# A change to a kernel

A Trainium2 kernel in raw Bass. Each change is traced through the code before it is run; then its result is given, and at the end why.

## The inputs

From the reference program:

~~~python
kernel_name = 'mk_xattn_seq_d1_seqx_r8_ac7d20'
_drawn_inputs = setup_inputs
def setup_inputs(seed: int=0):
    np.random.seed(seed)
    _w = jnp.asarray
    def _rec_inputs():
        import jax
        import jax.numpy as jnp
        _rk = jax.random.key(seed)
        x = -0.0002928 + 1 * jax.random.normal(jax.random.fold_in(_rk, 1), (16, 64, 256), jnp.float32)
        _lenS = 64 - jax.random.randint(jax.random.fold_in(_rk, 7), (16,), 0, max(1, 64 // 4) + 1, jnp.int32)
        _lenS2 = 64 - jax.random.randint(jax.random.fold_in(_rk, 8), (16,), 0, max(1, 64 // 4) + 1, jnp.int32)
        _ctx_2048P = jax.random.normal(jax.random.fold_in(_rk, 11), (16, 16, 256), jnp.float32)
        _ctx_2048c = jax.random.dirichlet(jax.random.fold_in(_rk, 511), 0.3 * jnp.ones((16,), jnp.float32), (16, 64))
        _ctx_2048t = jnp.einsum('bsk,bkd->bsd', _ctx_2048c, _ctx_2048P)
        _ctx_2048t = _ctx_2048t * jax.lax.rsqrt(jnp.mean(jnp.square(_ctx_2048t)) + 1e-12) * 0.953939
        ctx_2048 = -1.39393e-06 + 0.999914 * (_ctx_2048t + 0.3 * jax.random.normal(jax.random.fold_in(_rk, 611), (16, 64, 256), jnp.float32))
        return (x, ctx_2048)
    x, ctx_2048 = _rec_inputs()
    def _L0_xattn_setup():
        import jax, jax.numpy as jnp
        import numpy as np
        N, C, S, S2, H, CTX = (4, 64, 256, 256, 8, 64)
        EPS = 1e-05
        key = jax.random.key(seed)
        ks = jax.random.split(key, 6)
        sd = lambda fan: 1.0 / np.sqrt(fan)
        return {'input': jax.random.normal(ks[0], (N, C, S), jnp.float32), 'context': jax.random.normal(ks[1], (N, CTX, S2), jnp.float32), 'gamma': jnp.ones((C,), jnp.float32), 'beta': jnp.zeros((C,), jnp.float32), 'Wq': jax.random.normal(ks[2], (C * H, C), jnp.float32) * sd(C), 'bq': jnp.zeros((C * H,), jnp.float32), 'Wkv': jax.random.normal(ks[3], (C * H * 2, CTX), jnp.float32) * sd(CTX), 'bkv': jnp.zeros((C * H * 2,), jnp.float32), 'Wo': jax.random.normal(ks[4], (C, C * H), jnp.float32) * sd(C * H), 'bo': jnp.zeros((C,), jnp.float32)}
    _L0_xattn_all = _L0_xattn_setup()
    _L0_xattn_in = {k: v for k, v in _L0_xattn_all.items() if k in ('gamma', 'beta', 'Wq', 'bq', 'Wkv', 'bkv', 'Wo', 'bo')}
    del _L0_xattn_all
    return {'x': x, 'ctx_2048': ctx_2048, 'L0_xattn_gamma': _L0_xattn_in['gamma'], 'L0_xattn_beta': _L0_xattn_in['beta'], 'L0_xattn_Wq': _L0_xattn_in['Wq'], 'L0_xattn_bq': _L0_xattn_in['bq'], 'L0_xattn_Wkv': _L0_xattn_in['Wkv'], 'L0_xattn_bkv': _L0_xattn_in['bkv'], 'L0_xattn_Wo': _L0_xattn_in['Wo'], 'L0_xattn_bo': _L0_xattn_in['bo']}
def setup_inputs(seed=0):
    import zlib
    import numpy as np
    out = dict(_drawn_inputs(seed))
    spreads = {'L0_xattn_gamma': (1.0, 0.2),
     'L0_xattn_beta': (0.0, 0.1),
     'L0_xattn_bq': (0.0, 0.1),
     'L0_xattn_bkv': (0.0, 0.1),
     'L0_xattn_bo': (0.0, 0.1)}
    factors = {}
    for name, (base, spread) in spreads.items():
        noise = np.random.default_rng([zlib.crc32(name.encode()), seed]).standard_normal(out[name].shape)
        drawn = base * np.exp(spread * noise) if base else spread * noise
        out[name] = jnp.asarray(drawn.astype(out[name].dtype))
    for name, factor in factors.items():
        out[name] = (out[name] * factor).astype(out[name].dtype)
    return out
~~~

## The kernel

This version passes the check below. Parts that the changes do not touch are left out, as marked.

~~~python
import concourse.bass as bass
import concourse.mybir as mybir
from concourse.alu_op_type import AluOpType as ALU
from contextlib import ExitStack
N, C, S, H = 16, 64, 256, 8
P = 128
KT = S // P
PAIRS = H // 2
EPS = 1e-5
DIRECT = 2
T_EARLY = 6
T_AHEAD, MAX_AHEAD, AV_BEHIND = 14, 12, 3
CHUNK = 4
PIECES = ((0, 1), (1, 2), (2, 4), (4, 8), (8, 12), (12, 16))
U_TOP = 16384.0
U_W = C + 2
W_V, W_O, W_BV = 0, H * C, 2 * H * C
W_BO = W_BV + H
W_GAMMA, W_BETA = W_BO + 1, W_BO + 2
W_COLS = W_BETA + 1
def xattn_program(nc, x_in, x_tiles_in, ctx_in, ctx_flat_in, wq_in, wk_in, w_in, out):
    fp32, fp32r, fp16 = mybir.dt.float32, mybir.dt.float32r, mybir.dt.float16
    ACT = mybir.ActivationFunctionType
    X = mybir.AxisListType.X
    stack = ExitStack()
    with stack:
        def sb(name, shape, dt):
            return stack.enter_context(nc.sbuf_tensor(name, shape, dt))
        def ps(name, shape):
            return stack.enter_context(nc.psum_tensor(name, shape, fp32))
        def sem(name):
            return stack.enter_context(nc.semaphore(name))
# ... lines 33 to 53 left out
        b_sb = p_full[:, 0, :]
# ... lines 55 to 60 left out
        ctx_spread = z_n[:].rearrange("p q t k -> p (q t k)")
        z_4 = sb("z_4", [P, KT, 4 * C], fp32)
        z_2 = sb("z_2", [P, KT, 2 * C], fp32)
        z_1 = sb("z_1", [P, KT, C], fp32)
# ... lines 65 to 79 left out
        tops = sb("tops", [P, 2], fp32)
# ... lines 81 to 90 left out
        Z_W = C + 1
        dma_xt = [sem(f"dma_xt{c}") for c in range(N // CHUNK)]
        dma_x = [sem(f"dma_x{g}") for g in range(2)]
        dma_qk, dma_w, dma_flat = sem("dma_qk"), sem("dma_w"), sem("dma_flat")
        dma_c = [sem(f"dma_c{c}") for c in range(N // CHUNK)]
        pool_const, pool_a0, pool_u1 = sem("pool_const"), sem("pool_a0"), sem("pool_u1")
        pool_xn, dve_ones = sem("pool_xn"), sem("dve_ones")
        pool_c_hi, pool_c_lo, pool_xb = sem("pool_c_hi"), sem("pool_c_lo"), sem("pool_xb")
        dve_step = sem("dve_step")
        dve_stats, dve_q, dve_var, dve_xn, dve_xlo = sem("dve_stats"), sem("dve_q"), sem("dve_var"), sem("dve_xn"), sem("dve_xlo")
        dve_tops, dve_bound, dve_scale, dve_bo, dve_uscale, pool_b, dve_alo = sem("dve_tops"), sem("dve_bound"), sem("dve_scale"), sem("dve_bo"), sem("dve_uscale"), sem("pool_b"), sem("dve_alo")
        act_table, act_root, act_ahi, act_xhi, act_b = sem("act_table"), sem("act_root"), sem("act_ahi"), sem("act_xhi"), sem("act_b")
        pe_mean, pe_var, pe_a, pe_bw, pe_tops, pe_bound = sem("pe_mean"), sem("pe_var"), sem("pe_a"), sem("pe_bw"), sem("pe_tops"), sem("pe_bound")
        dma_xseq = [sem(f"dma_xseq{b}") for b in range(2)]
        dma_cmax = [sem(f"dma_cmax{b}") for b in range(2)]
        dma_cseq = [sem(f"dma_cseq{b}") for b in range(2)]
        dma_negmax = [sem(f"dma_negmax{b}") for b in range(2)]
        dma_out = [sem(f"dma_out{b}") for b in range(2)]
        pe_t, pe_s1, pe_s2, pe_av = sem("pe_t"), sem("pe_s1"), sem("pe_s2"), sem("pe_av")
        pe_u, pe_mt, pe_y = sem("pe_u"), sem("pe_mt"), sem("pe_y")
        act_thi, act_phi, act_p = sem("act_thi"), sem("act_phi"), sem("act_p")
        dve_tlo, dve_max, dve_inv, dve_zn = sem("dve_tlo"), sem("dve_max"), sem("dve_inv"), sem("dve_zn")
        dve_ulo, dve_y = sem("dve_ulo"), sem("dve_y")
        act_uhi, act_mt = sem("act_uhi"), sem("act_mt")
        pool_plo, pool_z4, dve_z2, dve_z1 = sem("pool_plo"), sem("pool_z4"), sem("dve_z2"), sem("dve_z1")
        block = stack.enter_context(nc.Block())
        def need(eng, s, count):
            if not (isinstance(count, int) and count <= 0):
                eng.wait_ge(s, count)
        def at(n, h, shift):
            dn, head = divmod(h + shift, H)
            seq = n + dn
            if isinstance(seq, int) and not 0 <= seq < N:
                return None
            return seq, dn, head
        def peeled_step(n, h, at_n, at_h):
            return isinstance(n, int) and (n, h) == (at_n, at_h)
        def direct(m):
            return isinstance(m, int) and m < DIRECT
        def chunks_by(n, m):
            return N // CHUNK if n == FIRST - 1 else m // CHUNK + 1
        def pieces_by(n, m):
            return len(PIECES) if n == FIRST - 1 else next(p for p, (_, end) in enumerate(PIECES) if m < end) + 1
        def t_banks(turn):
            return 3 if isinstance(turn, int) and turn < T_EARLY else 1
        def t_bank(turn):
            return (ps_t[:], ps_z[:, 0], ps_z[:, 1])[turn % 3 if t_banks(turn) == 3 else 0]
        PREPARE_X = {(-1, 7): 3, (0, 5): 4, (1, 3): 5}
        FIRST, LAST = 2, 11
        def run(eng, step):
            for n in range(-3, FIRST):
                for h in range(H):
                    step(n, n // 2, n % 2, h)
            with eng.Fori(FIRST // 2, (LAST + 1) // 2) as pair:
                for par in range(2):
                    for h in range(H):
                        step(pair * 2 + par, pair, par, h)
            for n in range(LAST + 1, N + 2):
                for h in range(H):
                    step(n, n // 2, n % 2, h)
        def fills(half, par, dn):
            return half + (par + dn) // 2 + 1
        def chunk(c):
            return slice(c * CHUNK, (c + 1) * CHUNK)
        def load_ctx(eng, c):
            for part in range(2):
                eng.dma_start(ctx_raw[part * C:(part + 1) * C, chunk(c)], ctx_in[:, chunk(c), :]).then_inc(dma_c[c], 16)
        @block.sync
        def _(sp):
            for c in range(N // CHUNK):
                sp.dma_start(x_res[:, chunk(c), :], x_tiles_in[:, chunk(c), :]).then_inc(dma_xt[c], 16)
            sp.dma_start(x_raw[:, chunk(0), :], x_in[:, chunk(0), :]).then_inc(dma_x[0], 16)
            load_ctx(sp, 0)
            sp.dma_start(ctx_spread, ctx_flat_in).then_inc(dma_flat, 16)
            load_ctx(sp, 1)
            sp.dma_start(x_raw[:, CHUNK:N, :], x_in[:, CHUNK:N, :]).then_inc(dma_x[1], 16)
            for c in range(2, N // CHUNK):
                load_ctx(sp, c)
            x_from, x_to, c_from = x_all[:].bitcast(fp32), x_seq[:].bitcast(fp32), c_all[:].bitcast(fp32)
            c_to, c_max_to, rows_from = c_seq[:].bitcast(fp32), c_max[:].bitcast(fp32), neg_max_rows[:].bitcast(fp32)
            t_b_to = t_b[:].bitcast(fp32)
            def step(n, half, par, h):
                if h == 3 and (e := at(n, 0, -2 * H)):
                    m, dn, _ = e
                    need(sp, dve_y, m + 1)
                    sp.dma_start(out[:, bass.ds(m, 1), :], x_res[:, bass.ds(m, 1), :]).then_inc(dma_out[par], 16)
                if h == 1 and (e := at(n, 0, H)):
                    m, dn, _ = e
                    q = (par + dn) % 2
                    need(sp, pe_s2, (n - 1) * H + H)
                    if isinstance(n, int):
                        need(sp, pool_c_lo, chunks_by(n, m))
                    for slot, rows in ((0, P), (1, C)):
                        sp.dma_start(c_to[0:rows, q, slot:slot + 1, :], c_from[0:rows, bass.ds(m, 1), :]).then_inc(dma_cseq[q], 16)
                if h == 5 and (e := at(n, 0, 3 * H)) and not direct(e[0]):
                    m, dn, _ = e
                    q = (par + dn) % 2
                    need(sp, pe_t, (n + 1) * PAIRS + PAIRS)
                    need(sp, pe_s1, (n + 1) * H + H)
                    if isinstance(n, int):
                        need(sp, act_xhi, pieces_by(n, m))
                        need(sp, dve_xlo, pieces_by(n, m))
                        need(sp, pool_c_lo, chunks_by(n, m))
                    for slot, rows in ((0, P), (1, C)):
                        sp.dma_start(x_to[0:rows, q, slot:slot + 1, :], x_from[0:rows, bass.ds(m, 1), :]).then_inc(dma_xseq[q], 16)
                    sp.dma_start(c_max_to[:, q:q + 1, :], c_from[:, bass.ds(m, 1), :]).then_inc(dma_cmax[q], 16)
                if h == 6 and (e := at(n, 0, H)):
                    m, dn, _ = e
                    q = (par + dn) % 2
                    need(sp, act_mt, m + 1)
                    sp.dma_start(t_b_to[C:C + 1, q, :, :].rearrange("o h (t s) -> o (h t) s", t=KT),
                                 rows_from[:, q, :]).then_inc(dma_negmax[q], 16)
            run(sp, step)
            for b in range(2):
                sp.wait_ge(dma_out[b], 16 * (N // 2))
        @block.tensor
        def _(pe):
            mm = nc.tensor.matmul
            def products_a(bank):
                for h in range(bank * H // 2, (bank + 1) * H // 2):
                    col = h % (H // 2) * 2 * C
                    last = mm(ps_max[:, bank, col:col + 2 * C].rearrange("p (d c) -> p d c", d=2), wq_bq[:, h, :],
                              wk_sb[:, h:h + 1, :].broadcast_to([C, 2, C]), start=True, stop=True)
                last.then_inc(pe_a, 1)
            pe.wait_ge(dma_qk, 16 * 2)
            products_a(0)
            pe.wait_ge(pool_const, 4)
            pe.wait_ge(dve_stats, N)
            for a in range(2):
                last = mm(ps_m[:, a * N:(a + 1) * N], mean_w[:], stats[:, :, 1 + 3 * a], start=True, stop=True)
            last.then_inc(pe_mean, 1)
            products_a(1)
            pe.wait_ge(dve_q, 1)
            mm(ps_m[:, 64:64 + 2 * N], mean_w[:], dev2[:].rearrange("p n a -> p (n a)"), start=True, stop=True).then_inc(pe_var, 1)
            pe.wait_ge(dma_w, 16 * 2)
            for h in range(H):
                wo_h = w_sb[0:C, W_O + h * C:W_O + (h + 1) * C]
                for half in range(2):
                    rows = slice(half * C, (half + 1) * C)
                    mm(ps_sc[rows, 0, h * C:(h + 1) * C], w_sb[0:C, W_V + h * C:W_V + (h + 1) * C], wo_h, start=True, stop=True)
                    last = mm(ps_sc[rows, 1, 0:1], wo_h, w_sb[0:C, W_BV + h:W_BV + h + 1], start=(h == 0), stop=(h == H - 1))
            last.then_inc(pe_bw, 1)
            def step(n, half, par, h):
                if peeled_step(n, h, -2, 5):
                    pe.wait_ge(dve_tops, 2)
                    nc.tensor.transpose(ps_m[0:1, 0:P], tops[:, 0:1], ident[:])
                    nc.tensor.transpose(ps_m[0:1, P:2 * P], tops[:, 1:2], ident[:]).then_inc(pe_tops, 1)
                if peeled_step(n, h, -2, 7):
                    pe.wait_ge(dve_bound, 1)
                    mm(ps_m[:, S:S + 1], ones_row[:], u_bound[:], start=True, stop=True).then_inc(pe_bound, 1)
                if h % 2 == 0 and (e := at(n, h, T_AHEAD)):
                    m, dn, head = e
                    q, turn = (par + dn) % 2, m * PAIRS + head // 2
# ... lines 244 to 295 left out
                if e := at(n, h, -AV_BEHIND):
# ... lines 297 to 303 left out
                    for qt in range(KT):
                        qs = slice(qt * P, (qt + 1) * P)
                        z0 = (qt * 2 + head % 2) * Z_W
                        for kt in range(KT):
                            u_h, u_l = u_hi[:, q, kt, head, 0:Z_W], u_lo[:, q, kt, head, :]
                            mm(ps_z[:, bank, z0:z0 + Z_W], p_hi[:, buf, kt, qs], u_h, start=(kt == 0), stop=False)
                            mm(ps_z[:, bank, z0:z0 + C], p_hi[:, buf, kt, qs], u_l, start=False, stop=False)
                            last = mm(ps_z[:, bank, z0:z0 + Z_W], p_lo[:, buf, kt, qs], u_h, start=False, stop=(kt == KT - 1))
                    last.then_inc(pe_av, 1)
                if h == 1 and (e := at(n, 0, -2 * H)):
                    m, dn, _ = e
                    need(pe, dve_z1, m + 1)
                    if at(n, 0, 0):
                        need(pe, dve_ulo, 2 * (n + 1))
                    nc.tensor.transpose(ps_m[:, 0:P], z_1[:].rearrange("p t c -> p (t c)"), ident[:]).then_inc(pe_y, 1)
                if h in (3, 7) and (e := at(n, 0, H)):
                    m, dn, _ = e
                    q, kt = (par + dn) % 2, h // 4
                    keys = slice(kt * P, (kt + 1) * P)
                    if kt == 0:
                        need(pe, dma_cseq[q], 32 * fills(half, par, dn))
                        if isinstance(m, int) and m == 0:
                            need(pe, pool_b, 3)
                        need(pe, dve_y, n - 1)
                    else:
                        need(pe, act_mt, n + 2)
                    mm(ps_m[:], c_seq[:, q, 0, keys], b_w[:, 0, :], start=True, stop=False)
                    mm(ps_m[:], c_seq[0:C, q, 1, keys], b_w[0:C, 1, :], start=False, stop=True).then_inc(pe_u, 1)
                if h == 5 and (e := at(n, 0, H)):
                    m, dn, _ = e
                    need(pe, dve_max, (m + 1) * H)
                    need(pe, dve_ulo, 2 * m + 1)
                    nc.tensor.transpose(ps_m[0:H * KT, 0:P], neg_max[:, (par + dn) % 2, :, :].rearrange("p h t -> p (h t)"),
                                        ident[:]).then_inc(pe_mt, 1)
            run(pe, step)
        @block.scalar
        def _(act):
            act.dma_start(wq_bq, wq_in).then_inc(dma_qk, 16)
            act.dma_start(wk_sb, wk_in).then_inc(dma_qk, 16)
            act.dma_start(w_sb[0:C, :], w_in).then_inc(dma_w, 16)
            act.dma_start(w_sb[C:P, W_BO:W_COLS], w_in[:, W_BO:W_COLS]).then_inc(dma_w, 16)
            act.wait_ge(pool_const, 3)
            nc.scalar.activation(warm[:], ones_row[:, 0:1], ACT.Sqrt).then_inc(act_table, 1)
            def a_high(bank):
                def hi(to, rows):
                    nc.scalar.activation(to[:, bank * H // 2:(bank + 1) * H // 2, :].rearrange("p h c -> p (h c)"), ps_max[rows, bank, :],
                                         ACT.Copy, scale=C ** -0.5).then_inc(act_ahi, 1)
                act.wait_ge(pe_a, bank + 1)
                hi(a_hi[0:C], slice(0, C))
                hi(a_lo[C:C + 1], slice(C, C + 1))
                hi(a_hi[C:P], slice(0, C))
            def x_high(p):
                first, end = PIECES[p]
                if first < CHUNK:
                    act.wait_ge(dve_xn, end)
                else:
                    act.wait_ge(pool_xn, end - CHUNK)
                piece = xn[:, p % 2, 0:end - first, :]
                if first < DIRECT:
                    for slot in range(2):
                        last = nc.scalar.activation(x_seq[0:C, first:end, slot, :], piece, ACT.Copy)
                else:
                    last = nc.scalar.activation(x_all[0:C, first:end, :], piece, ACT.Copy)
                last.then_inc(act_xhi, 1)
            act.wait_ge(pool_a0, 1)
            a_high(0)
            act.wait_ge(dve_var, 1)
            nc.scalar.activation(root[:], var[:], ACT.Sqrt).then_inc(act_root, 1)
            a_high(1)
            act.wait_ge(act_table, 1)
            nc.scalar.activation(warm[:], ones_row[:, 0:1], ACT.Exp).then_inc(act_table, 1)
            x_high(0)
            x_high(1)
            act.wait_ge(pe_bw, 1)
            nc.scalar.activation(b_sb, ps_sc[:, 0, :], ACT.Copy).then_inc(act_b, 1)
            x_high(2)
            def step(n, half, par, h):
                if (p := PREPARE_X.get((n, h)) if isinstance(n, int) else None):
                    x_high(p)
                if h % 2 == 0 and (e := at(n, h, T_AHEAD)):
                    m, dn, head = e
                    need(act, pe_t, m * PAIRS + head // 2 + 1)
                    need(act, pe_s2, (m - 2) * H + head + 2)
                    nc.scalar.activation(t_a[:, (par + dn) % 2, head:head + 2, :].rearrange("p h s -> p (h s)"),
                                         t_bank(m * PAIRS + head // 2), ACT.Copy).then_inc(act_thi, 1)
                if e := at(n, h, 0):
                    m, dn, head = e
                    buf = head % 4
                    scores = ps_sc[:, head % 2, :]
                    need(act, pe_s2, m * H + head + 1)
                    need(act, pe_av, m * H + head - 3)
                    nc.scalar.activation(p_hi[:, buf, :, :].rearrange("p t s -> p (t s)"), scores, ACT.Exp).then_inc(act_phi, 1)
                    need(act, pool_plo, m * H + head - 1)
                    nc.scalar.activation(p_full[:, head % 2, :], scores, ACT.Exp).then_inc(act_p, 1)
                if h in (3, 7) and (e := at(n, 0, H)):
                    m, dn, _ = e
                    q, kt = (par + dn) % 2, h // 4
                    need(act, pe_u, 2 * m + kt + 1)
                    need(act, pe_av, (n - 1) * H + H)
                    if isinstance(m, int):
                        need(act, pool_u1, 1)
                    nc.scalar.activation(u_hi[:, q, kt, :, 0:C], ps_m[:].rearrange("p (h c) -> p h c", h=H), ACT.Copy).then_inc(act_uhi, 1)
                if h == 5 and (e := at(n, 0, H)):
                    m, dn, _ = e
                    q = (par + dn) % 2
                    need(act, pe_mt, m + 1)
                    need(act, dma_negmax[q], 16 * (fills(half, par, dn) - 1))
                    nc.scalar.activation(neg_max_rows[:, q, :], ps_m[0:H * KT, 0:P], ACT.Copy).then_inc(act_mt, 1)
            run(act, step)
        @block.gpsimd
        def _(pool):
            nc.gpsimd.memset(ident[:], 0.0).then_inc(pool_const, 1)
            nc.gpsimd.memset(mean_w[:], 1.0 / (2 * P)).then_inc(pool_const, 1)
            nc.gpsimd.memset(ones_row[:], 1.0).then_inc(pool_const, 1)
            pool.wait_ge(pool_const, 3)
            nc.gpsimd.affine_select(out=ident[:], in_=ident[:], compare_op=ALU.not_equal, fill=1.0, base=0,
                                    pattern=[[-1, P]], channel_multiplier=1).then_inc(pool_const, 1)
            pool.wait_ge(pool_const, 4)
            nc.gpsimd.memset(a_lo[C:P].bitcast(fp32), 0.0).then_inc(pool_a0, 1)
            pool.wait_ge(pool_a0, 1)
            nc.gpsimd.memset(u_hi[:, :, :, :, C:U_W], 1.0).then_inc(pool_u1, 1)
            pool.wait_ge(pool_u1, 1)
            def split_ctx(c):
                pool.wait_ge(dma_c[c], 32)
                nc.gpsimd.tensor_scalar(c_all[:, chunk(c), :], ctx_raw[:, chunk(c), :], 1.0, 1.0, ALU.mult, ALU.mult).then_inc(pool_c_hi, 1)
                pool.wait_ge(pool_c_hi, c + 1)
                nc.gpsimd.tensor_tensor(c_all[C:P, chunk(c), :], ctx_raw[C:P, chunk(c), :], c_all[C:P, chunk(c), :].bitcast(fp32),
                                        ALU.subtract).then_inc(pool_c_lo, 1)
                pool.wait_ge(pool_c_lo, c + 1)
            def normalise(p):
                first, end = PIECES[p]
                pool.wait_ge(dma_x[1], 16)
                pool.wait_ge(dve_scale, 1)
                need(pool, act_xhi, p - 1)
                need(pool, dve_xlo, p - 1)
                for n in range(first, end):
                    nc.gpsimd.tensor_scalar(xn[:, p % 2, n - first, :], x_raw[:, n, :], xn_scale[0:C, n:n + 1], xn_shift[0:C, n:n + 1],
                                            ALU.mult, ALU.add).then_inc(pool_xn, 1)
                pool.wait_ge(pool_xn, end - CHUNK)
            split_ctx(0)
            split_ctx(1)
            normalise(3)
            pool.wait_ge(dve_uscale, 1)
            nc.gpsimd.tensor_scalar(b_sb, b_sb, 1.0, u_scale[:], ALU.mult, ALU.mult).then_inc(pool_b, 1)
            pool.wait_ge(pool_b, 1)
            nc.gpsimd.tensor_scalar(b_w[:, 0, :], b_sb, 1.0, 1.0, ALU.mult, ALU.mult).then_inc(pool_b, 1)
            pool.wait_ge(pool_b, 2)
            nc.gpsimd.tensor_tensor(b_w[0:C, 1, :], b_sb[0:C], b_w[0:C, 0, :].bitcast(fp32), ALU.subtract).then_inc(pool_b, 1)
            pool.wait_ge(pool_b, 3)
            split_ctx(2)
            split_ctx(3)
            pool.wait_ge(dve_bo, 1)
            nc.gpsimd.tensor_scalar(x_res[:], x_res[:], 1.0, bo2[:], ALU.mult, ALU.add).then_inc(pool_xb, 1)
            def step(n, half, par, h):
                if peeled_step(n, h, 0, 1):
                    normalise(4)
                if peeled_step(n, h, 0, 6):
                    normalise(5)
                if e := at(n, h, 0):
                    m, dn, head = e
                    buf = head % 4
                    need(pool, act_p, m * H + head + 1)
                    need(pool, pe_av, m * H + head - 3)
                    nc.gpsimd.tensor_tensor(p_lo[:, buf, :, :].rearrange("p t s -> p (t s)"), p_full[:, head % 2, :],
                                            p_hi[:, buf, :, :].rearrange("p t s -> p (t s)"), ALU.subtract).then_inc(pool_plo, 1)
                if h == 3 and (e := at(n, 0, -H)):
                    m, dn, _ = e
                    z = z_n[:, (par + dn) % 2, :, :]
                    need(pool, dve_zn, (m + 1) * PAIRS)
                    need(pool, dve_z2, m)
                    nc.gpsimd.tensor_tensor(z_4[:], z[:, :, 0:4 * C], z[:, :, 4 * C:8 * C], ALU.add).then_inc(pool_z4, 1)
            run(pool, step)
        @block.vector
        def _(dve):
            steps = [0]
            def chain(instruction):
                steps[0] += 1
                instruction.then_inc(dve_step, 1)
                dve.wait_ge(dve_step, steps[0])
            def normalise(p):
                first, end = PIECES[p]
                need(dve, act_xhi, p - 1)
                need(dve, dve_xlo, p - 1)
                for n in range(first, end):
                    nc.vector.tensor_scalar(xn[:, p % 2, n - first, :], x_raw[:, n, :], xn_scale[0:C, n:n + 1], xn_shift[0:C, n:n + 1],
                                            ALU.mult, ALU.add).then_inc(dve_xn, 1)
            def x_low(p):
                first, end = PIECES[p]
                dve.wait_ge(act_xhi, p + 1)
                to = x_seq[:, first:end, 0, :] if first < DIRECT else x_all[:, first:end, :]
                nc.vector.tensor_tensor(to[C:P], xn[:, p % 2, 0:end - first, :], to[0:C].bitcast(fp32), ALU.subtract).then_inc(dve_xlo, 1)
            def a_low(bank):
                dve.wait_ge(act_ahi, 3 * bank + 2)
                for to, hi in ((slice(0, C), a_hi[0:C]), (slice(C + 32, C + 33), a_lo[C:C + 1])):
                    heads = slice(bank * H // 2, (bank + 1) * H // 2)
                    nc.vector.scalar_tensor_tensor(out=a_lo[to, heads, :].rearrange("p h c -> p (h c)"), in0=ps_max[to, bank, :],
                                                   scalar=C ** -0.5, in1=hi[:, heads, :].bitcast(fp32).rearrange("p h c -> p (h c)"),
                                                   op0=ALU.mult, op1=ALU.subtract).then_inc(dve_alo, 1)
            nc.vector.memset(x_seq[C:P, :, 1, :].bitcast(fp32), 1.0).then_inc(dve_ones, 1)
            nc.vector.memset(c_seq[C:P, :, 1, :].bitcast(fp32), 1.0).then_inc(dve_ones, 1)
            for n in range(N):
                if n % CHUNK == 0:
                    dve.wait_ge(dma_xt[n // CHUNK], 16)
                nc.vector.bn_stats(stats[:, n, :], x_res[:, n, :]).then_inc(dve_stats, 1)
            dve.wait_ge(pe_mean, 1)
            chain(nc.vector.tensor_reduce(mu[:], ps_m[:, 0:2 * N].rearrange("p (a n) -> p n a", a=2), X, ALU.add))
            mu2 = mu[:].rearrange("p (n a) -> p n a", a=1).broadcast_to([P, N, 2])
            parts = stats[:].rearrange("p n (a k) -> p n a k", a=2)
            chain(nc.vector.tensor_tensor(dev[:], parts[:, :, :, 1], mu2, ALU.subtract))
            chain(nc.vector.tensor_tensor(dev2[:], dev[:], dev[:], ALU.mult))
            nc.vector.scalar_tensor_tensor(out=dev2[:], in0=parts[:, :, :, 2], scalar=2.0 / P, in1=dev2[:], op0=ALU.mult,
                                           op1=ALU.add).then_inc(dve_q, 1)
            dve.wait_ge(pe_var, 1)
            chain(nc.vector.tensor_reduce(var[:], ps_m[:, 64:64 + 2 * N].rearrange("p (n a) -> p n a", a=2), X, ALU.add))
            nc.vector.tensor_scalar_add(var[:], var[:], EPS).then_inc(dve_var, 1)
            dve.wait_ge(act_root, 1)
            chain(nc.vector.reciprocal(y0[:], root[:]))
            chain(nc.vector.tensor_tensor(y1[:], y0[:], y0[:], ALU.mult))
            chain(nc.vector.tensor_tensor(y1[:], y1[:], var[:], ALU.mult))
            chain(nc.vector.tensor_scalar(y2[:], y1[:], -0.5, 1.5, ALU.mult, ALU.add))
            chain(nc.vector.tensor_tensor(rstd[:], y0[:], y2[:], ALU.mult))
            dve.wait_ge(dma_w, 16 * 2)
            chain(nc.vector.tensor_scalar(xn_scale[0:C], rstd[0:C], w_sb[0:C, W_GAMMA:W_GAMMA + 1], None, ALU.mult))
            chain(nc.vector.tensor_tensor(xn_shift[0:C], mu[0:C], xn_scale[0:C], ALU.mult))
            nc.vector.tensor_scalar(xn_shift[0:C], xn_shift[0:C], -1.0, w_sb[0:C, W_BETA:W_BETA + 1], ALU.mult, ALU.add).then_inc(dve_scale, 1)
            dve.wait_ge(dve_scale, 1)
            dve.wait_ge(dma_x[0], 16)
            normalise(0)
            a_low(0)
            x_low(0)
            normalise(1)
            a_low(1)
            x_low(1)
            dve.wait_ge(dma_flat, 16)
            nc.vector.tensor_reduce(tops[:, 0:1], ctx_spread, X, ALU.max, apply_absolute_value=True).then_inc(dve_tops, 1)
            dve.wait_ge(act_b, 1)
            nc.vector.tensor_reduce(tops[:, 1:2], b_sb, X, ALU.max, apply_absolute_value=True).then_inc(dve_tops, 1)
            dve.wait_ge(pe_bw, 1)
            nc.vector.tensor_tensor(bo2[:], ps_sc[:, 1, 0:1], w_sb[:, W_BO:W_BO + 1], ALU.add).then_inc(dve_bo, 1)
            normalise(2)
            x_low(2)
            def step(n, half, par, h):
                if peeled_step(n, h, -2, 7):
                    dve.wait_ge(pe_tops, 1)
                    chain(nc.vector.tensor_reduce(top[:], ps_m[0:1, 0:2 * P].rearrange("p (a q) -> p a q", a=2), X, ALU.max))
                    nc.vector.tensor_tensor(u_bound[:], top[:, 0:1], top[:, 1:2], ALU.mult).then_inc(dve_bound, 1)
                if peeled_step(n, h, -1, 0):
                    dve.wait_ge(pe_bound, 1)
                    chain(nc.vector.tensor_scalar(u_unscale[:], ps_m[:, S:S + 1], C / U_TOP, 1e-30, ALU.mult, ALU.max))
                    nc.vector.reciprocal(u_scale[:], u_unscale[:]).then_inc(dve_uscale, 1)
                if (p := PREPARE_X.get((n, h)) if isinstance(n, int) else None):
                    x_low(p)
                if h % 2 == 0 and (e := at(n, h, T_AHEAD)):
                    m, dn, head = e
# ... lines 558 to 570 left out
                if e := at(n, h, MAX_AHEAD):
                    m, dn, head = e
                    need(dve, pe_s1, m * H + head + 1)
                    nc.vector.tensor_reduce(neg_max[:, (par + dn) % 2, head, :],
                                            ps_max[:, head % 2, :].rearrange("p (t s) -> p t s", t=KT), X, ALU.max,
                                            negate=True).then_inc(dve_max, 1)
                if e := z_step:
                    m, dn, head = e
                    need(dve, dve_inv, m * PAIRS + head // 2 + 1)
                    nc.vector.tensor_tensor(z_n[:, (par + dn) % 2, :, head // 2 * P:(head // 2 + 1) * P].rearrange("p t (k c) -> p t k c", k=2),
                                            sums[:, :, :, 0:C], inv.broadcast_to([P, KT, 2, C]), ALU.mult).then_inc(dve_zn, 1)
                if h == 5 and (e := at(n, 0, -H)):
                    m, dn, _ = e
                    need(dve, pool_z4, m + 1)
                    nc.vector.tensor_tensor(z_2[:], z_4[:, :, 0:2 * C], z_4[:, :, 2 * C:4 * C], ALU.add).then_inc(dve_z2, 1)
                if h == 7 and (e := at(n, 0, -H)):
                    m, dn, _ = e
                    need(dve, dve_z2, m + 1)
                    need(dve, pe_y, m)
                    nc.vector.tensor_tensor(z_1[:], z_2[:, :, 0:C], z_2[:, :, C:2 * C], ALU.add).then_inc(dve_z1, 1)
                if h == 1 and (e := at(n, 0, -2 * H)):
                    m, dn, _ = e
                    q = (par + dn) % 2
                    need(dve, pe_y, m + 1)
                    if isinstance(m, int):
                        need(dve, pool_xb, 1)
                    nc.vector.scalar_tensor_tensor(out=x_res[:, bass.ds(m, 1), :], in0=ps_m[:, 0:P].rearrange("p (o s) -> p o s", o=1),
                                                   scalar=u_unscale[:], in1=x_res[:, bass.ds(m, 1), :], op0=ALU.mult,
                                                   op1=ALU.add).then_inc(dve_y, 1)
                if h in (3, 7) and (e := at(n, 0, H)):
                    m, dn, _ = e
                    q, kt = (par + dn) % 2, h // 4
                    need(dve, act_uhi, 2 * m + kt + 1)
                    nc.vector.tensor_tensor(u_lo[:, q, kt, :, :], ps_m[:].rearrange("p (h c) -> p h c", h=H), u_hi[:, q, kt, :, 0:C],
                                            ALU.subtract).then_inc(dve_ulo, 1)
            run(dve, step)
def kernel(x, ctx_2048, L0_xattn_gamma, L0_xattn_beta, L0_xattn_Wq, L0_xattn_bq, L0_xattn_Wkv, L0_xattn_bkv, L0_xattn_Wo,
           L0_xattn_bo):
# ... lines 609 to 611 left out
    def heads(w):
        w = np.asarray(w).reshape(H, C, -1)
        return w.transpose(1, 0, 2).reshape(C, -1)
# ... lines 615 to 632 left out
    ins = [nc.dram_tensor(k, a.shape, mybir.dt.float32, kind="ExternalInput").ap() for k, a in arrays.items()]
    out = nc.dram_tensor("out", (P, N, P), mybir.dt.float32, kind="ExternalOutput").ap()
# ... lines 635 to 639 left out
~~~

## The check

Each version is built for the chip and then run in the instruction-level simulator with its race detector on. The run must end, and the outputs must be finite and agree with the reference within bounds. A version can fail by a data race, a semaphore race, a deadlock, NaN or inf, wrong values, a read of memory that it has not written, or a refusal by the build. The simulator fills memory that was never written with NaN and refuses most reads of bytes that still belong to an earlier tile.

## Change 1, to the kernel above

~~~diff
--- before.py
+++ after.py
@@ -12,6 +12,7 @@
 T_AHEAD, MAX_AHEAD, AV_BEHIND = 14, 12, 3
 CHUNK = 4
 PIECES = ((0, 1), (1, 2), (2, 4), (4, 8), (8, 12), (12, 16))
+TOP_WIDTHS = (N * C * S // P // 2, N * C * S // P // 4, N * C * S // P // 8)
 U_TOP = 16384.0
 U_W = C + 2
 W_V, W_O, W_BV = 0, H * C, 2 * H * C
@@ -94,6 +95,7 @@
         dma_qk, dma_w, dma_flat = sem("dma_qk"), sem("dma_w"), sem("dma_flat")
         dma_c = [sem(f"dma_c{c}") for c in range(N // CHUNK)]
         pool_const, pool_a0, pool_u1 = sem("pool_const"), sem("pool_a0"), sem("pool_u1")
+        pool_top = sem("pool_top")
         pool_xn, dve_ones = sem("pool_xn"), sem("dve_ones")
         pool_c_hi, pool_c_lo, pool_xb = sem("pool_c_hi"), sem("pool_c_lo"), sem("pool_xb")
         dve_step = sem("dve_step")
@@ -112,7 +114,7 @@
         dve_tlo, dve_max, dve_inv, dve_zn = sem("dve_tlo"), sem("dve_max"), sem("dve_inv"), sem("dve_zn")
         dve_ulo, dve_y = sem("dve_ulo"), sem("dve_y")
         act_uhi, act_mt = sem("act_uhi"), sem("act_mt")
-        pool_plo, pool_z4, dve_z2, dve_z1 = sem("pool_plo"), sem("pool_z4"), sem("dve_z2"), sem("dve_z1")
+        pool_plo, pool_z4, dve_z2, pool_z1 = sem("pool_plo"), sem("pool_z4"), sem("dve_z2"), sem("pool_z1")
         block = stack.enter_context(nc.Block())
         def need(eng, s, count):
             if not (isinstance(count, int) and count <= 0):
@@ -135,7 +137,7 @@
             return 3 if isinstance(turn, int) and turn < T_EARLY else 1
         def t_bank(turn):
             return (ps_t[:], ps_z[:, 0], ps_z[:, 1])[turn % 3 if t_banks(turn) == 3 else 0]
-        PREPARE_X = {(-1, 7): 3, (0, 5): 4, (1, 3): 5}
+        PREPARE_X = {(-1, 1): 2, (0, 0): 3, (0, 5): 4, (1, 3): 5}
         FIRST, LAST = 2, 11
         def run(eng, step):
             for n in range(-3, FIRST):
@@ -148,6 +150,12 @@
             for n in range(LAST + 1, N + 2):
                 for h in range(H):
                     step(n, n // 2, n % 2, h)
+        def u_step(n, h):
+            if isinstance(n, int) and (n, h) in ((-1, 7), (0, 1)):
+                return 0, -n, n + 1
+            if h in (3, 7) and not (isinstance(n, int) and n < 0) and (e := at(n, 0, H)):
+                return e[0], 1, h // 4
+            return None
         def fills(half, par, dn):
             return half + (par + dn) // 2 + 1
         def chunk(c):
@@ -214,12 +222,12 @@
                 last.then_inc(pe_a, 1)
             pe.wait_ge(dma_qk, 16 * 2)
             products_a(0)
+            products_a(1)
             pe.wait_ge(pool_const, 4)
             pe.wait_ge(dve_stats, N)
             for a in range(2):
                 last = mm(ps_m[:, a * N:(a + 1) * N], mean_w[:], stats[:, :, 1 + 3 * a], start=True, stop=True)
             last.then_inc(pe_mean, 1)
-            products_a(1)
             pe.wait_ge(dve_q, 1)
             mm(ps_m[:, 64:64 + 2 * N], mean_w[:], dev2[:].rearrange("p n a -> p (n a)"), start=True, stop=True).then_inc(pe_var, 1)
             pe.wait_ge(dma_w, 16 * 2)
@@ -231,11 +239,11 @@
                     last = mm(ps_sc[rows, 1, 0:1], wo_h, w_sb[0:C, W_BV + h:W_BV + h + 1], start=(h == 0), stop=(h == H - 1))
             last.then_inc(pe_bw, 1)
             def step(n, half, par, h):
-                if peeled_step(n, h, -2, 5):
+                if peeled_step(n, h, -2, 7):
                     pe.wait_ge(dve_tops, 2)
                     nc.tensor.transpose(ps_m[0:1, 0:P], tops[:, 0:1], ident[:])
                     nc.tensor.transpose(ps_m[0:1, P:2 * P], tops[:, 1:2], ident[:]).then_inc(pe_tops, 1)
-                if peeled_step(n, h, -2, 7):
+                if peeled_step(n, h, -1, 2):
                     pe.wait_ge(dve_bound, 1)
                     mm(ps_m[:, S:S + 1], ones_row[:], u_bound[:], start=True, stop=True).then_inc(pe_bound, 1)
                 if h % 2 == 0 and (e := at(n, h, T_AHEAD)):
@@ -312,19 +320,27 @@
                     last.then_inc(pe_av, 1)
                 if h == 1 and (e := at(n, 0, -2 * H)):
                     m, dn, _ = e
-                    need(pe, dve_z1, m + 1)
+                    need(pe, pool_z1, m + 1)
                     if at(n, 0, 0):
                         need(pe, dve_ulo, 2 * (n + 1))
                     nc.tensor.transpose(ps_m[:, 0:P], z_1[:].rearrange("p t c -> p (t c)"), ident[:]).then_inc(pe_y, 1)
-                if h in (3, 7) and (e := at(n, 0, H)):
-                    m, dn, _ = e
-                    q, kt = (par + dn) % 2, h // 4
+                if e := u_step(n, h):
+                    m, dn, kt = e
+                    q = (par + dn) % 2
                     keys = slice(kt * P, (kt + 1) * P)
-                    if kt == 0:
+                    if isinstance(m, int) and m == 0:
+                        if kt == 0:
+                            need(pe, dma_cseq[q], 32)
+                            need(pe, pool_b, 3)
+                            need(pe, act_mt, 1)
+                        else:
+                            need(pe, dve_ulo, 1)
+                    elif kt == 0:
                         need(pe, dma_cseq[q], 32 * fills(half, par, dn))
-                        if isinstance(m, int) and m == 0:
-                            need(pe, pool_b, 3)
-                        need(pe, dve_y, n - 1)
+                        if isinstance(n, int) and n < 2:
+                            need(pe, dve_ulo, 2 * m)
+                        else:
+                            need(pe, dve_y, n - 1)
                     else:
                         need(pe, act_mt, n + 2)
                     mm(ps_m[:], c_seq[:, q, 0, keys], b_w[:, 0, :], start=True, stop=False)
@@ -332,7 +348,10 @@
                 if h == 5 and (e := at(n, 0, H)):
                     m, dn, _ = e
                     need(pe, dve_max, (m + 1) * H)
-                    need(pe, dve_ulo, 2 * m + 1)
+                    if isinstance(m, int) and m == 0:
+                        need(pe, dve_uscale, 1)
+                    else:
+                        need(pe, dve_ulo, 2 * m + 1)
                     nc.tensor.transpose(ps_m[0:H * KT, 0:P], neg_max[:, (par + dn) % 2, :, :].rearrange("p h t -> p (h t)"),
                                         ident[:]).then_inc(pe_mt, 1)
             run(pe, step)
@@ -354,10 +373,10 @@
                 hi(a_hi[C:P], slice(0, C))
             def x_high(p):
                 first, end = PIECES[p]
-                if first < CHUNK:
+                if first < DIRECT:
                     act.wait_ge(dve_xn, end)
                 else:
-                    act.wait_ge(pool_xn, end - CHUNK)
+                    act.wait_ge(pool_xn, end - DIRECT)
                 piece = xn[:, p % 2, 0:end - first, :]
                 if first < DIRECT:
                     for slot in range(2):
@@ -367,16 +386,15 @@
                 last.then_inc(act_xhi, 1)
             act.wait_ge(pool_a0, 1)
             a_high(0)
+            a_high(1)
             act.wait_ge(dve_var, 1)
             nc.scalar.activation(root[:], var[:], ACT.Sqrt).then_inc(act_root, 1)
-            a_high(1)
             act.wait_ge(act_table, 1)
             nc.scalar.activation(warm[:], ones_row[:, 0:1], ACT.Exp).then_inc(act_table, 1)
             x_high(0)
             x_high(1)
             act.wait_ge(pe_bw, 1)
             nc.scalar.activation(b_sb, ps_sc[:, 0, :], ACT.Copy).then_inc(act_b, 1)
-            x_high(2)
             def step(n, half, par, h):
                 if (p := PREPARE_X.get((n, h)) if isinstance(n, int) else None):
                     x_high(p)
@@ -395,11 +413,11 @@
                     nc.scalar.activation(p_hi[:, buf, :, :].rearrange("p t s -> p (t s)"), scores, ACT.Exp).then_inc(act_phi, 1)
                     need(act, pool_plo, m * H + head - 1)
                     nc.scalar.activation(p_full[:, head % 2, :], scores, ACT.Exp).then_inc(act_p, 1)
-                if h in (3, 7) and (e := at(n, 0, H)):
-                    m, dn, _ = e
-                    q, kt = (par + dn) % 2, h // 4
+                if e := u_step(n, h):
+                    m, dn, kt = e
+                    q = (par + dn) % 2
                     need(act, pe_u, 2 * m + kt + 1)
-                    need(act, pe_av, (n - 1) * H + H)
+                    need(act, pe_av, (m - 1) * H)
                     if isinstance(m, int):
                         need(act, pool_u1, 1)
                     nc.scalar.activation(u_hi[:, q, kt, :, 0:C], ps_m[:].rearrange("p (h c) -> p h c", h=H), ACT.Copy).then_inc(act_uhi, 1)
@@ -432,17 +450,22 @@
                 pool.wait_ge(pool_c_lo, c + 1)
             def normalise(p):
                 first, end = PIECES[p]
-                pool.wait_ge(dma_x[1], 16)
+                pool.wait_ge(dma_x[first // CHUNK > 0], 16)
                 pool.wait_ge(dve_scale, 1)
                 need(pool, act_xhi, p - 1)
                 need(pool, dve_xlo, p - 1)
                 for n in range(first, end):
                     nc.gpsimd.tensor_scalar(xn[:, p % 2, n - first, :], x_raw[:, n, :], xn_scale[0:C, n:n + 1], xn_shift[0:C, n:n + 1],
                                             ALU.mult, ALU.add).then_inc(pool_xn, 1)
-                pool.wait_ge(pool_xn, end - CHUNK)
+                pool.wait_ge(pool_xn, end - DIRECT)
             split_ctx(0)
+            normalise(2)
+            pool.wait_ge(dma_flat, 16)
+            for step, width in enumerate(TOP_WIDTHS):
+                nc.gpsimd.tensor_tensor(ctx_spread[:, 0:width], ctx_spread[:, 0:width], ctx_spread[:, width:2 * width],
+                                        ALU.abs_max).then_inc(pool_top, 1)
+                pool.wait_ge(pool_top, step + 1)
             split_ctx(1)
-            normalise(3)
             pool.wait_ge(dve_uscale, 1)
             nc.gpsimd.tensor_scalar(b_sb, b_sb, 1.0, u_scale[:], ALU.mult, ALU.mult).then_inc(pool_b, 1)
             pool.wait_ge(pool_b, 1)
@@ -450,6 +473,7 @@
             pool.wait_ge(pool_b, 2)
             nc.gpsimd.tensor_tensor(b_w[0:C, 1, :], b_sb[0:C], b_w[0:C, 0, :].bitcast(fp32), ALU.subtract).then_inc(pool_b, 1)
             pool.wait_ge(pool_b, 3)
+            normalise(3)
             split_ctx(2)
             split_ctx(3)
             pool.wait_ge(dve_bo, 1)
@@ -472,6 +496,11 @@
                     need(pool, dve_zn, (m + 1) * PAIRS)
                     need(pool, dve_z2, m)
                     nc.gpsimd.tensor_tensor(z_4[:], z[:, :, 0:4 * C], z[:, :, 4 * C:8 * C], ALU.add).then_inc(pool_z4, 1)
+                if h == 6 and (e := at(n, 0, -H)):
+                    m, dn, _ = e
+                    need(pool, dve_z2, m + 1)
+                    need(pool, pe_y, m)
+                    nc.gpsimd.tensor_tensor(z_1[:], z_2[:, :, 0:C], z_2[:, :, C:2 * C], ALU.add).then_inc(pool_z1, 1)
             run(pool, step)
         @block.vector
         def _(dve):
@@ -505,6 +534,7 @@
                 if n % CHUNK == 0:
                     dve.wait_ge(dma_xt[n // CHUNK], 16)
                 nc.vector.bn_stats(stats[:, n, :], x_res[:, n, :]).then_inc(dve_stats, 1)
+            a_low(0)
             dve.wait_ge(pe_mean, 1)
             chain(nc.vector.tensor_reduce(mu[:], ps_m[:, 0:2 * N].rearrange("p (a n) -> p n a", a=2), X, ALU.add))
             mu2 = mu[:].rearrange("p (n a) -> p n a", a=1).broadcast_to([P, N, 2])
@@ -513,6 +543,7 @@
             chain(nc.vector.tensor_tensor(dev2[:], dev[:], dev[:], ALU.mult))
             nc.vector.scalar_tensor_tensor(out=dev2[:], in0=parts[:, :, :, 2], scalar=2.0 / P, in1=dev2[:], op0=ALU.mult,
                                            op1=ALU.add).then_inc(dve_q, 1)
+            a_low(1)
             dve.wait_ge(pe_var, 1)
             chain(nc.vector.tensor_reduce(var[:], ps_m[:, 64:64 + 2 * N].rearrange("p (n a) -> p n a", a=2), X, ALU.add))
             nc.vector.tensor_scalar_add(var[:], var[:], EPS).then_inc(dve_var, 1)
@@ -529,25 +560,23 @@
             dve.wait_ge(dve_scale, 1)
             dve.wait_ge(dma_x[0], 16)
             normalise(0)
-            a_low(0)
+            normalise(1)
             x_low(0)
-            normalise(1)
-            a_low(1)
             x_low(1)
-            dve.wait_ge(dma_flat, 16)
-            nc.vector.tensor_reduce(tops[:, 0:1], ctx_spread, X, ALU.max, apply_absolute_value=True).then_inc(dve_tops, 1)
-            dve.wait_ge(act_b, 1)
-            nc.vector.tensor_reduce(tops[:, 1:2], b_sb, X, ALU.max, apply_absolute_value=True).then_inc(dve_tops, 1)
             dve.wait_ge(pe_bw, 1)
             nc.vector.tensor_tensor(bo2[:], ps_sc[:, 1, 0:1], w_sb[:, W_BO:W_BO + 1], ALU.add).then_inc(dve_bo, 1)
-            normalise(2)
-            x_low(2)
             def step(n, half, par, h):
-                if peeled_step(n, h, -2, 7):
+                if peeled_step(n, h, -2, 5):
+                    dve.wait_ge(act_b, 1)
+                    nc.vector.tensor_reduce(tops[:, 1:2], b_sb, X, ALU.max, apply_absolute_value=True).then_inc(dve_tops, 1)
+                    dve.wait_ge(pool_top, len(TOP_WIDTHS))
+                    nc.vector.tensor_reduce(tops[:, 0:1], ctx_spread[:, 0:TOP_WIDTHS[-1]], X, ALU.max,
+                                            apply_absolute_value=True).then_inc(dve_tops, 1)
+                if peeled_step(n, h, -1, 0):
                     dve.wait_ge(pe_tops, 1)
                     chain(nc.vector.tensor_reduce(top[:], ps_m[0:1, 0:2 * P].rearrange("p (a q) -> p a q", a=2), X, ALU.max))
                     nc.vector.tensor_tensor(u_bound[:], top[:, 0:1], top[:, 1:2], ALU.mult).then_inc(dve_bound, 1)
-                if peeled_step(n, h, -1, 0):
+                if peeled_step(n, h, -1, 3):
                     dve.wait_ge(pe_bound, 1)
                     chain(nc.vector.tensor_scalar(u_unscale[:], ps_m[:, S:S + 1], C / U_TOP, 1e-30, ALU.mult, ALU.max))
                     nc.vector.reciprocal(u_scale[:], u_unscale[:]).then_inc(dve_uscale, 1)
@@ -583,11 +612,6 @@
                     m, dn, _ = e
                     need(dve, pool_z4, m + 1)
                     nc.vector.tensor_tensor(z_2[:], z_4[:, :, 0:2 * C], z_4[:, :, 2 * C:4 * C], ALU.add).then_inc(dve_z2, 1)
-                if h == 7 and (e := at(n, 0, -H)):
-                    m, dn, _ = e
-                    need(dve, dve_z2, m + 1)
-                    need(dve, pe_y, m)
-                    nc.vector.tensor_tensor(z_1[:], z_2[:, :, 0:C], z_2[:, :, C:2 * C], ALU.add).then_inc(dve_z1, 1)
                 if h == 1 and (e := at(n, 0, -2 * H)):
                     m, dn, _ = e
                     q = (par + dn) % 2
@@ -597,9 +621,9 @@
                     nc.vector.scalar_tensor_tensor(out=x_res[:, bass.ds(m, 1), :], in0=ps_m[:, 0:P].rearrange("p (o s) -> p o s", o=1),
                                                    scalar=u_unscale[:], in1=x_res[:, bass.ds(m, 1), :], op0=ALU.mult,
                                                    op1=ALU.add).then_inc(dve_y, 1)
-                if h in (3, 7) and (e := at(n, 0, H)):
-                    m, dn, _ = e
-                    q, kt = (par + dn) % 2, h // 4
+                if e := u_step(n, h):
+                    m, dn, kt = e
+                    q = (par + dn) % 2
                     need(dve, act_uhi, 2 * m + kt + 1)
                     nc.vector.tensor_tensor(u_lo[:, q, kt, :, :], ps_m[:].rearrange("p (h c) -> p h c", h=H), u_hi[:, q, kt, :, 0:C],
                                             ALU.subtract).then_inc(dve_ulo, 1)
~~~

### Trace

1. The diff, in order.
- `TOP_WIDTHS`: 16·64·256/128 = 2048, so (1024, 512, 256).
- Semaphores: `pool_top` is new and `dve_z1` becomes `pool_z1`.
- `PREPARE_X`: piece 2 at (-1,1), piece 3 moved to (0,0).
- `u_step`: m=0 halves at (-1,7) and (0,1); others stay at h 3 and 7.
- PE: `products_a(1)` earlier, tops transposes at (-2,7), bound at (-1,2), new waits around `ps_m`.
- ACT: `a_high(1)` before `dve_var`, `x_high(2)` into the steps.
- Pool: `normalise(2)`, a folding of `ctx_spread`, `normalise(3)` later, `z_1`.
- DVE: `a_low` earlier, `normalise(2)` and `z_1` removed, `x_low(2)` into the steps, tops and bounds moved later.

2. Prologue order of the `a` products. PE issues both halves into `ps_max` banks 0 and 1 after `dma_qk`, with no wait on a consumer. ACT runs `a_high(0)` and `a_high(1)` on `pe_a` 1 and 2 and `pool_a0`. DVE `a_low(0)` waits `act_ahi` 2, and `a_low(1)` waits 5, after it has incremented `dve_q`. ACT reaches count 6 without needing DVE, so no cycle exists.

3. Does an early `a_low(0)` meet the third `hi`? The third writes `a_hi[C:P]`; DVE reads `a_hi[0:C]` and `a_lo[C:C+1]`, both covered by count 2, and writes `a_lo[0:64]` and row 96. `pool_a0` precedes ACT's increments, which covers the memset. No written byte overlaps. Both instructions do read `ps_max[0:C, bank]`: ACT's third `hi` and DVE's first `a_low` are not ordered against each other. Formerly `act_root` and `act_xhi` stood between them. The Trainium skill's PSUM page says two engines reading one bank and quadrant at once raise a collision. It is read against read, and it needs DVE to arrive at its wait before the third `hi` ends. DVE first runs 16 `bn_stats` behind four DMAs for bank 0, and the mean chain for bank 1, so the overlap is possible, not certain. This stays open as a risk.

4. Pieces of x. DVE does `normalise(0)`, `normalise(1)` into `xn` slots 0 and 1; ACT waits `dve_xn` 1 and 2. `x_low` waits `act_xhi` 1 and 2. Pool's `normalise(2)` waits `dma_x[0]`, `dve_scale`, `act_xhi` 1 and `dve_xlo` 1, so slot 0 is free. It adds 2 to `pool_xn`, matching `end - DIRECT` = 4-2. Piece 3 adds 4, total 6 = 8-2; piece 4 ends at 10 and piece 5 at 14. `normalise(3)` waits count 2 of both readers, slot 1 is free. `normalise(4)` at (0,1) needs 3, met by (-1,1); `normalise(5)` at (0,6) needs 4, met by (0,0). SP at (-1,5) takes m=2 with `act_xhi` 3; at (1,5) it wants 6, and (1,3) supplies it.

5. The fold. `ctx_spread` has 2·2·512 = 2048 columns, so [0:1024] with [1024:2048] fits, then 512, then 256. Input and output coincide exactly at `in0`; `in1` is disjoint. Each step is followed by `pool.wait_ge(pool_top, step + 1)`, which the Trainium skill's synchronisation rules would accept for any cross-core concern. The operands are all SBUF. `abs_max` of magnitudes followed by a maximum with absolute value yields the same top. The DVE reduce waits `pool_top` 3. Later `z_n` writes come from DVE behind that reduce, so Pool's fold cannot touch them. The loop variable `step` is rebound by the later `def step`.

6. Bound chain: does it cycle? DVE (-2,5) needs `act_b` and `pool_top` 3; Pool's top needs `act_xhi` 1 and `dve_xlo` 1, both before the steps. PE (-2,7) needs `dve_tops` 2; DVE (-1,0) needs `pe_tops`; PE (-1,2) needs `dve_bound`; DVE (-1,3) needs `pe_bound`. Pool waits `dve_uscale`, then `pool_b` reaches 3. ACT (-1,1) needs `pool_xn` 2, given before Pool's `dve_uscale` wait. PE (-1,7) needs `pool_b` 3. ACT (0,0) needs `pool_xn` 6, which follows `pool_b` on Pool and asks only for earlier counts. Everything moves forward.

7. `ps_m` trips. The transposes overwrite columns 0 to 255 after `dve_tops`, later than DVE's var read. Column 256 is written after `dve_bound`. At (-1,5) the mt transpose needs `dve_uscale` 1, so column 256 has been read. U kt=0 of m=0 at (-1,7) needs `act_mt` 1. Kt=1 at (0,1) needs `dve_ulo` 1. At (0,3), m=1 needs `dve_ulo` 2; at (0,5) 3; at (0,7) `act_mt` 2; at (1,3) `dve_ulo` 4. At (2,1) the y transpose needs `dve_ulo` 6, and (2,3) needs `dve_y` 1. In the loop n is symbolic, so the `dve_y` branch holds. At n=15, m would be 16 and `at` returns None.

8. `u_step` indices. (-1,7) gives (0, 1, 0): par 1, q 0. (0,1) gives (0, 0, 1): q 0. Negative n at h 3 gives none. ACT's `(m - 1) * H` equals the former `(n - 1) * H + H`. `u_hi` for m=0 completes at (0,1), before AV's first trip (0,3). The AV waits themselves are left out.

9. `c_seq[0]` is now read by PE at (0,1). SP rewrites it at (1,1) for m=2 after `pe_s2` 8. S2 of head 7 is issued at (0,7), so it follows (0,1) in PE order; the Trainium skill says matmuls complete in program order.

10. `b_sb` is `p_full[:, 0]`. ACT overwrites it at (0,0). Before that ACT waited `pe_u` 1 at (-1,7), which follows `pool_b` 3; DVE's top read precedes `dve_uscale`. Ordered.

11. `z_1` on Pool. It waits `dve_z2` m+1 and `pe_y` m, so its source is written and PE has read the last `z_1`. Does DVE's next `z_2` overwrite a live read? It waits `pool_z4` for m+1, issued after this `z_1` on Pool; the skill's GPSIMD page has each core finish its share in order, and completion needs all eight, so `z_1` has finished reading. Last trip: Pool (16,6) gives `pool_z1` 16, met by PE (17,1).

12. Removed waits: DVE's `dma_flat` moves to Pool, `act_b` into the step. `bo2` keeps `pe_bw` and its earlier `dma_w`. Nothing is left unwaited.

13. Weighing: no cycle and no unordered write appears on the printed lines. The one weak place is step 3's concurrent reads of a `ps_max` bank; it is possible only, and writes nothing shared. The riskiest new access otherwise is the `ps_m` reuse for m=0, closed by `need(pe, act_mt, 1)` and `need(pe, dve_ulo, 1)`. A pass is the forecast, with a bank conflict as the likeliest alternative.

Verdict before the run: it passes the check (chance of passing: 75 in 100).

### Result

The version was refused by the build.

~~~text
AssertionError: tensor_tensor on nc.gpsimd: abs_max with in0 dt.float32, in1 dt.float32 and out dt.float32 has no Pool-engine datapath: with a floating-point out the Pool engine runs only pow, or add, subtract and mult on floating-point inputs (neuron-cc: NCC_IBIR766 "the Pool engine only supports pow/add/subtract/mult for float TensorTensor", or NCC_IXCG966 / NCC_IXCG083 when in0 is a 32- or 64-bit integer); use nc.vector.tensor_tensor
  line 659, in kernel: xattn_program(nc, *ins, out)
  line 431, in xattn_program: @block.gpsimd
  line 465, in _: nc.gpsimd.tensor_tensor(ctx_spread[:, 0:width], ctx_spread[:, 0:width], ctx_spread[:, width:2 * width],
~~~

## Trying a fix

The message refuses `abs_max` on `nc.gpsimd.tensor_tensor` with two fp32 inputs and an fp32 output; with a floating-point output the Pool engine runs only pow, add, subtract and mult. It names the fold of `ctx_spread` in the `@block.gpsimd` body, line 465. The change added that loop over `TOP_WIDTHS`, and its first pass, width 1024, is already refused; widths 512 and 256 would be too. Step 5 traced the ranges and the maximum, but not the engine's operations. The maximum of magnitudes can be taken on DVE, whose `tensor_reduce` already does it with `apply_absolute_value=True`. Folding on DVE would touch 1024 + 512 + 256 columns and then reduce 256, so one reduce over all 2048 is the simpler form. It must wait `dma_flat` 16 itself, because `pool_top` goes with the fold. No other printed Pool instruction uses a maximum: `z_1` is an add.

~~~diff
--- before.py
+++ after.py
@@ -13,5 +13,4 @@
 CHUNK = 4
 PIECES = ((0, 1), (1, 2), (2, 4), (4, 8), (8, 12), (12, 16))
-TOP_WIDTHS = (N * C * S // P // 2, N * C * S // P // 4, N * C * S // P // 8)
 U_TOP = 16384.0
 U_W = C + 2
@@ -96,5 +95,4 @@
         dma_c = [sem(f"dma_c{c}") for c in range(N // CHUNK)]
         pool_const, pool_a0, pool_u1 = sem("pool_const"), sem("pool_a0"), sem("pool_u1")
-        pool_top = sem("pool_top")
         pool_xn, dve_ones = sem("pool_xn"), sem("dve_ones")
         pool_c_hi, pool_c_lo, pool_xb = sem("pool_c_hi"), sem("pool_c_lo"), sem("pool_xb")
@@ -461,9 +459,4 @@
             split_ctx(0)
             normalise(2)
-            pool.wait_ge(dma_flat, 16)
-            for step, width in enumerate(TOP_WIDTHS):
-                nc.gpsimd.tensor_tensor(ctx_spread[:, 0:width], ctx_spread[:, 0:width], ctx_spread[:, width:2 * width],
-                                        ALU.abs_max).then_inc(pool_top, 1)
-                pool.wait_ge(pool_top, step + 1)
             split_ctx(1)
             pool.wait_ge(dve_uscale, 1)
@@ -570,7 +563,6 @@
                     dve.wait_ge(act_b, 1)
                     nc.vector.tensor_reduce(tops[:, 1:2], b_sb, X, ALU.max, apply_absolute_value=True).then_inc(dve_tops, 1)
-                    dve.wait_ge(pool_top, len(TOP_WIDTHS))
-                    nc.vector.tensor_reduce(tops[:, 0:1], ctx_spread[:, 0:TOP_WIDTHS[-1]], X, ALU.max,
-                                            apply_absolute_value=True).then_inc(dve_tops, 1)
+                    dve.wait_ge(dma_flat, 16)
+                    nc.vector.tensor_reduce(tops[:, 0:1], ctx_spread, X, ALU.max, apply_absolute_value=True).then_inc(dve_tops, 1)
                 if peeled_step(n, h, -1, 0):
                     dve.wait_ge(pe_tops, 1)
~~~

The only refused instruction is gone, and the reduce that replaces it is the one the passing kernel used, with its `dma_flat` wait. `dve_tops` still reaches 2, and SP's load of `ctx_spread` waits on nothing, so no cycle is added. The build stopped before any run, so a second fault may have been hidden: the `ps_max` reads of step 3, the `ps_m` waits, or a left-out wait that assumed the old order. That keeps the forecast below certainty. Chance of passing: 77 in 100.

The patched version failed with a data race.

~~~text
PsumBankConflict: PSUM bank conflict (core 0): DVE READ(ps_max) and the earlier Activation READ(ps_max) both use PSUM bank 0, partitions 0-31, and nothing orders them: the earlier instruction is Activation instruction #8 and engine DVE is only synchronized with Activation instructions through #7. Two engines may not access one 2048-byte PSUM bank within the same 32-partition quadrant at the same time, reads included and whether or not their bytes overlap (here partitions 0-63 on Activation and 0-63 on DVE): the bank is one single-ported RAM per partition and the hardware does not arbitrate. On trn2 the NEFF runs to completion and NRT reports TRAINIUM_NC_ERROR_TYPE_PSUM_COLLISION (NRT_EXEC_COMPLETED_WITH_ERR, code 1004), a colliding read can return corrupted data and a colliding Activation or DVE write is mostly dropped; measured for every pairing of a PE write, an Activation read or write and a DVE read or write in one block, clean across quadrants and across banks. Order the two with a semaphore wait, or put them on different banks. (neuron-cc's scheduler fences such pairs, in a pas
~~~

### A second try, on top of the first

The first try cured the build refusal; with it gone, a second fault shows, the one that step 3 left open. The message pairs a DVE read of `ps_max` bank 0 with Activation instruction #8, DVE being synchronised only through #7. `hi` runs three times per bank, each reading `ps_max[rows, bank, :]`. `a_low(0)` waits `act_ahi` 2, which leaves out the third, `hi(a_hi[C:P], slice(0, C))`. Formerly `act_root` stood between, and `act_xhi` for bank 1; moving `a_low` ahead took both away. The wait has to cover all three reads: `3 * bank + 3`, so 3 and 6. Bank 1 has the same gap at count 5, and the one line mends both. Moving `a_low` back would undo the change. In the reverse direction ACT reads each bank only before DVE does.

~~~diff
--- before.py
+++ after.py
@@ -516,5 +516,5 @@
                 nc.vector.tensor_tensor(to[C:P], xn[:, p % 2, 0:end - first, :], to[0:C].bitcast(fp32), ALU.subtract).then_inc(dve_xlo, 1)
             def a_low(bank):
-                dve.wait_ge(act_ahi, 3 * bank + 2)
+                dve.wait_ge(act_ahi, 3 * bank + 3)
                 for to, hi in ((slice(0, C), a_hi[0:C]), (slice(C + 32, C + 33), a_lo[C:C + 1])):
                     heads = slice(bank * H // 2, (bank + 1) * H // 2)
~~~

Counts 3 and 6 are reached by ACT on `pool_a0` and `pe_a` alone, with no DVE increment before them, so no cycle arises, and DVE reads each `ps_max` bank after ACT's last read of it. The other printed hand-overs, on `ps_m` and `ps_sc`, each have a wait or separate banks. What remains is a conflict or race later in the steps, behind left-out waits, since the run stopped early in the prologue. Chance of passing: 80 in 100.

The patched version passed the check.

The run confirms both patches together and cures both faults, though the patched version was not run on a chip. The wait was not tested without the first patch. The patched version gives up Pool's share of the maximum, and `a_low` can no longer overlap the third `hi` of its bank, an overlap the bank rule forbids. The second try says that moving `a_low` back would undo the change; it would undo only that part of it. The second forecast says "on `pool_a0` and `pe_a` alone"; ACT also passes `act.wait_ge(pool_const, 3)` first.

## Why change 1 failed

The rule that decides the refusal comes from the build's message: Pool's `tensor_tensor` with a floating-point output has a short list of operations, and a maximum is not on it. Before the change the absolute maximum stood on `nc.vector`, behind DVE's own wait for the load.

The second fault has its own rule, from the PSUM page of the Trainium skill and the run's message: two engines must be ordered on one bank and quadrant, reads against reads included. Before the change, waits placed there for other data happened to supply that order.

On a chip. The build refuses this version, so no program exists and nothing reaches a chip.

The trace in hindsight. Step 5 went wrong. It quoted the fold's operation, "`abs_max` of magnitudes followed by a maximum with absolute value yields the same top", and checked widths, overlap, memory and waits, but never asked whether the Pool engine has `ALU.abs_max` for float32. A sign in the printed code was that the fold was the only Pool `tensor_tensor` whose operation was neither `add` nor `subtract`.

Step 3 found the second fault and named the waits that had stood between the two reads, but left it as "possible, not certain" because of when DVE is likely to arrive. Likely timing is no order: the check asks whether a wait separates the accesses, and the first try's run showed that none did. Step 12 was false where it closed with "Nothing is left unwaited": the order that `act_root` and `act_xhi` had given the reads of `ps_max` was gone. Step 13 then weighed it lightly as one that "writes nothing shared", which the bank rule does not excuse. Both faults were in the printed lines, so the forecast of 75 was too high.

To carry over. When a change moves an elementwise step from the Vector engine to Pool, check the ALU operation with its dtypes against what Pool accepts, not only the operands' memory and the waits; float32 `tensor_tensor` there takes only pow, add, subtract and mult. When it moves a PSUM read earlier, find the waits that order it, before or after, against every other engine's access to that bank and quadrant, reads included; likely timing does not count.
